# Tokenizer phase: norm-estimate work for the next channel set moved to another PSUM bank and interleaved per chain across the Tensor, Scalar and Vector engines

A Trainium2 kernel in raw Bass, reviewed for correctness before it was run.

## The reference

~~~python
import numpy as np
import jax
import jax.numpy as jnp
def _softmax(x, axis=-1):
    return jax.nn.softmax(x, axis=axis)
def _gelu(x):
    return jax.nn.gelu(x, approximate=True)
def _silu(x):
    return jax.nn.silu(x)
def _sigmoid(x):
    return jax.nn.sigmoid(x)
def _layernorm(x, axis=-1, eps=1e-05):
    m = jnp.mean(x, axis=axis, keepdims=True)
    v = jnp.var(x, axis=axis, keepdims=True)
    return (x - m) / jnp.sqrt(v + eps)
def _scatter_add(tgt, idx, src, axis=0):
    return tgt.at[idx].add(src)
def _segment_sum(src, seg, n):
    return jax.ops.segment_sum(src, seg, n)
kernel_name = 'mk_vit_tower_cls_d1_tok_img2048_r4_b93541'
def setup_inputs(seed: int=0):
    np.random.seed(seed)
    _w = jnp.asarray
    def _rec_inputs():
        import jax
        import jax.numpy as jnp
        _rk = jax.random.key(seed)
        x = -0.0043416 + 0.998921 * jax.random.normal(jax.random.fold_in(_rk, 1), (64, 64, 64, 2), jnp.float32)
        cls_tok = 0.02 * jax.random.normal(jax.random.fold_in(_rk, 5), (1, 1, 512), jnp.float32)
        return (x, cls_tok)
    x, cls_tok = _rec_inputs()
    def _L0_tok_setup():
        import jax, jax.numpy as jnp
        import numpy as np
        H, N, CH = (64, 64, 1)
        def _r2c(x):
            return x[..., 0] + 1j * x[..., 1]
        def _bilinear(dt, Ac, Bc):
            n = Ac.shape[-1]
            I = jnp.eye(n, dtype=Ac.dtype)
            half = (dt.astype(Ac.real.dtype) / 2)[:, None]
            A_back = I - half * Ac
            A_fwd = I + half * Ac
            dB = dt.astype(Ac.dtype) * jnp.linalg.solve(A_back, Bc[..., None])[..., 0]
            dA = jnp.linalg.solve(A_back, A_fwd)
            return (dA, dB)
        def _krylov(L, dA, dB):
            x = dB[..., None]
            A_ = dA
            while x.shape[-1] < L:
                x = jnp.concatenate([x, jnp.einsum('hnm,hml->hnl', A_, x)], axis=-1)
                A_ = A_ @ A_
            return x[..., :L]
        key = jax.random.key(seed)
        kA, kB, kC, kdt = jax.random.split(key, 4)
        M = jax.random.normal(kA, (H, N, N, 2), dtype=jnp.float32) / np.float32(np.sqrt(N))
        Mc = _r2c(M)
        Ac = 0.5 * (Mc - jnp.conjugate(jnp.swapaxes(Mc, -1, -2))) - 0.5 * jnp.eye(N, dtype=Mc.dtype)
        A = jnp.stack([Ac.real, Ac.imag], axis=-1)
        B = jax.random.normal(kB, (H, N, 2), dtype=jnp.float32)
        C = jax.random.normal(kC, (CH, H, N, 2), dtype=jnp.float32)
        log_dt = jax.random.uniform(kdt, (H, 1), dtype=jnp.float32, minval=np.float32(np.log(0.001)), maxval=np.float32(np.log(0.1)))
        return {'A': A, 'B': B, 'C': C, 'log_dt': log_dt, 'L': 512}
    _L0_tok_all = _L0_tok_setup()
    _L0_tok_in = {k: v for k, v in _L0_tok_all.items() if k in ('A', 'B', 'log_dt')}
    del _L0_tok_all
    def _L0_attn_setup():
        import jax, jax.numpy as jnp
        import numpy as np
        B, S, D, H = (4, 512, 512, 16)
        DK = D // H
        key = jax.random.key(seed)
        ks = jax.random.split(key, 9)
        def xavier(k, shape):
            fan_in, fan_out = (shape[1], shape[0])
            limit = (6.0 / (fan_in + fan_out)) ** 0.5
            return jax.random.uniform(k, shape, jnp.float32, -limit, limit)
        return {'x': jax.random.normal(ks[0], (B, S, D), jnp.float32), 'Wq': xavier(ks[1], (D, D)), 'bq': jnp.zeros((D,), jnp.float32), 'Wk': xavier(ks[2], (D, D)), 'bk': jnp.zeros((D,), jnp.float32), 'Wv': xavier(ks[3], (D, D)), 'bv': jnp.zeros((D,), jnp.float32), 'Wo': xavier(ks[4], (D, D)), 'bo': jnp.zeros((D,), jnp.float32)}
    _L0_attn_all = _L0_attn_setup()
    _L0_attn_in = {k: v for k, v in _L0_attn_all.items() if k in ('Wq', 'bq', 'Wk', 'bk', 'Wv', 'bv', 'Wo', 'bo')}
    del _L0_attn_all
    def _L0_ffn_setup():
        import jax, jax.numpy as jnp
        import numpy as np
        B, S, H, F, E, R, K = (2, 256, 512, 1792, 8, 32, 2)
        def _gather_slot(a_all, e):
            return jnp.take_along_axis(a_all, e[:, None, None], axis=1)[:, 0]
        key = jax.random.key(seed)
        ks = jax.random.split(key, 12)
        sc = 0.02
        n = lambda k, shape, s: jax.random.normal(k, shape, dtype=jnp.float32) * s
        return {'hidden_states': n(ks[0], (B, S, H), 1.0), 'Wg': n(ks[1], (E, H), sc), 'W1': n(ks[2], (F, H), sc), 'W2': n(ks[3], (H, F), sc), 'W3': n(ks[4], (F, H), sc), 'A1': n(ks[5], (E, R, H), sc), 'B1': n(ks[6], (E, F, R), sc), 'A2': n(ks[7], (E, R, F), sc), 'B2': n(ks[8], (E, H, R), sc), 'A3': n(ks[9], (E, R, H), sc), 'B3': n(ks[10], (E, F, R), sc)}
    _L0_ffn_all = _L0_ffn_setup()
    _L0_ffn_in = {k: v for k, v in _L0_ffn_all.items() if k in ('Wg', 'W1', 'W2', 'W3', 'A1', 'B1', 'A2', 'B2', 'A3', 'B3')}
    del _L0_ffn_all
    return {'x': x, 'cls_tok': cls_tok, 'L0_tok_A': _L0_tok_in['A'], 'L0_tok_B': _L0_tok_in['B'], 'L0_tok_log_dt': _L0_tok_in['log_dt'], 'L0_attn_Wq': _L0_attn_in['Wq'], 'L0_attn_bq': _L0_attn_in['bq'], 'L0_attn_Wk': _L0_attn_in['Wk'], 'L0_attn_bk': _L0_attn_in['bk'], 'L0_attn_Wv': _L0_attn_in['Wv'], 'L0_attn_bv': _L0_attn_in['bv'], 'L0_attn_Wo': _L0_attn_in['Wo'], 'L0_attn_bo': _L0_attn_in['bo'], 'L0_ffn_Wg': _L0_ffn_in['Wg'], 'L0_ffn_W1': _L0_ffn_in['W1'], 'L0_ffn_W2': _L0_ffn_in['W2'], 'L0_ffn_W3': _L0_ffn_in['W3'], 'L0_ffn_A1': _L0_ffn_in['A1'], 'L0_ffn_B1': _L0_ffn_in['B1'], 'L0_ffn_A2': _L0_ffn_in['A2'], 'L0_ffn_B2': _L0_ffn_in['B2'], 'L0_ffn_A3': _L0_ffn_in['A3'], 'L0_ffn_B3': _L0_ffn_in['B3']}
def reference(x, cls_tok, L0_tok_A, L0_tok_B, L0_tok_log_dt, L0_attn_Wq, L0_attn_bq, L0_attn_Wk, L0_attn_bk, L0_attn_Wv, L0_attn_bv, L0_attn_Wo, L0_attn_bo, L0_ffn_Wg, L0_ffn_W1, L0_ffn_W2, L0_ffn_W3, L0_ffn_A1, L0_ffn_B1, L0_ffn_A2, L0_ffn_B2, L0_ffn_A3, L0_ffn_B3):
    import jax
    import jax.numpy as jnp
    def _L0_tok_ref(A, B, C, log_dt, L):
        import jax, jax.numpy as jnp
        import numpy as np
        H, N, CH = (64, 64, 1)
        def _r2c(x):
            return x[..., 0] + 1j * x[..., 1]
        def _bilinear(dt, Ac, Bc):
            n = Ac.shape[-1]
            I = jnp.eye(n, dtype=Ac.dtype)
            half = (dt.astype(Ac.real.dtype) / 2)[:, None]
            A_back = I - half * Ac
            A_fwd = I + half * Ac
            dB = dt.astype(Ac.dtype) * jnp.linalg.solve(A_back, Bc[..., None])[..., 0]
            dA = jnp.linalg.solve(A_back, A_fwd)
            return (dA, dB)
        def _krylov(L, dA, dB):
            x = dB[..., None]
            A_ = dA
            while x.shape[-1] < L:
                x = jnp.concatenate([x, jnp.einsum('hnm,hml->hnl', A_, x)], axis=-1)
                A_ = A_ @ A_
            return x[..., :L]
        Ac, Bc, Cc = (_r2c(A), _r2c(B), _r2c(C))
        dt = jnp.exp(log_dt)
        dA, dB = _bilinear(dt, Ac, Bc)
        x = _krylov(L, dA, dB)
        k = jnp.einsum('chn,hnl->chl', Cc, x).real.astype(jnp.float32)
        return k
    def _L0_attn_ref(x, Wq, bq, Wk, bk, Wv, bv, Wo, bo):
        import jax, jax.numpy as jnp
        import numpy as np
        B, S, D, H = (4, 512, 512, 16)
        DK = D // H
        b, s, d = x.shape
        scale = DK ** 0.5
        def proj(W, bias):
            y = jnp.einsum('bsd,ed->bse', x, W) + bias
            return y.reshape(b, s, H, DK).transpose(0, 2, 1, 3)
        Q, K, V = (proj(Wq, bq), proj(Wk, bk), proj(Wv, bv))
        scores = jnp.einsum('bhqd,bhkd->bhqk', Q, K) / scale
        causal = jnp.triu(jnp.ones((s, s), dtype=bool), k=1)
        scores = jnp.where(causal[None, None], -jnp.inf, scores)
        attn = jax.nn.softmax(scores, axis=-1)
        ctx = jnp.einsum('bhqk,bhkd->bhqd', attn, V)
        ctx = ctx.transpose(0, 2, 1, 3).reshape(b, s, d)
        out = jnp.einsum('bsd,ed->bse', ctx, Wo) + bo
        return out
    def _L0_ffn_ref(hidden_states, Wg, W1, W2, W3, A1, B1, A2, B2, A3, B3):
        import jax, jax.numpy as jnp
        import numpy as np
        B, S, H, F, E, R, K = (2, 256, 512, 1792, 8, 32, 2)
        def _gather_slot(a_all, e):
            return jnp.take_along_axis(a_all, e[:, None, None], axis=1)[:, 0]
        b, s, h = hidden_states.shape
        x = hidden_states.reshape(-1, h)
        nE = Wg.shape[0]
        logits = x @ Wg.T
        probs = jax.nn.softmax(logits.astype(jnp.float32), axis=-1)
        rw, sel = jax.lax.top_k(probs, K)
        rw = (rw / rw.sum(axis=-1, keepdims=True)).astype(x.dtype)
        base1 = x @ W1.T
        base3 = x @ W3.T
        a1_all = jnp.einsum('th,erh->ter', x, A1)
        a3_all = jnp.einsum('th,erh->ter', x, A3)
        out = jnp.zeros_like(x)
        for k in range(K):
            e = sel[:, k]
            mask = jax.nn.one_hot(e, nE, dtype=x.dtype)
            a1 = _gather_slot(a1_all, e)
            a3 = _gather_slot(a3_all, e)
            lora1 = jnp.einsum('ter,efr->tf', mask[:, :, None] * a1[:, None, :], B1)
            lora3 = jnp.einsum('ter,efr->tf', mask[:, :, None] * a3[:, None, :], B3)
            x1 = base1 + lora1
            x3 = base3 + lora3
            x2 = jax.nn.silu(x1) * x3
            down = x2 @ W2.T
            a2_all = jnp.einsum('tf,erf->ter', x2, A2)
            a2 = _gather_slot(a2_all, e)
            lora2 = jnp.einsum('ter,ehr->th', mask[:, :, None] * a2[:, None, :], B2)
            out = out + (down + lora2) * rw[:, k:k + 1]
        return out.reshape(b, s, h)
    h = _L0_tok_ref(L0_tok_A, L0_tok_B, x, L0_tok_log_dt, 512)
    h = jnp.concatenate([jnp.broadcast_to(cls_tok, (h.shape[0], 1, h.shape[2])), h], axis=1)
    h = h + _L0_attn_ref(_layernorm(h, axis=-1), L0_attn_Wq, L0_attn_bq, L0_attn_Wk, L0_attn_bk, L0_attn_Wv, L0_attn_bv, L0_attn_Wo, L0_attn_bo)
    h = h + _L0_ffn_ref(_layernorm(h, axis=-1), L0_ffn_Wg, L0_ffn_W1, L0_ffn_W2, L0_ffn_W3, L0_ffn_A1, L0_ffn_B1, L0_ffn_A2, L0_ffn_B2, L0_ffn_A3, L0_ffn_B3)
    return h
_drawn_inputs = setup_inputs
def setup_inputs(seed=0):
    import zlib
    import numpy as np
    out = dict(_drawn_inputs(seed))
    spreads = {'L0_attn_bq': (0.0, 0.1),
     'L0_attn_bk': (0.0, 0.8),
     'L0_attn_bv': (0.0, 0.1),
     'L0_attn_bo': (0.0, 0.1)}
    factors = {'L0_ffn_A1': 3.625,
     'L0_ffn_B1': 3.597,
     'L0_ffn_A2': 3.623,
     'L0_ffn_B2': 3.647,
     'L0_ffn_A3': 3.539,
     'L0_ffn_B3': 3.531}
    for name, (base, spread) in spreads.items():
        noise = np.random.default_rng([zlib.crc32(name.encode()), seed]).standard_normal(out[name].shape)
        drawn = base * np.exp(spread * noise) if base else spread * noise
        out[name] = jnp.asarray(drawn.astype(out[name].dtype))
    for name, factor in factors.items():
        out[name] = (out[name] * factor).astype(out[name].dtype)
    return out
~~~

## The kernel before

This version passed the check below.

Parts that the change does not touch are left out, as marked.

~~~python
from contextlib import ExitStack
import concourse.bass as bass
from concourse import mybir
F32 = mybir.dt.float32
F16 = mybir.dt.float16
BF16 = mybir.dt.bfloat16
ACT = mybir.ActivationFunctionType
ALU = mybir.AluOpType
AX = mybir.AxisListType
P = 128
W_SCALE = 64.0
W_UNSCALE = 1.0 / W_SCALE
def tokenizer_phase(nc, arena, attn_w, attn_pair, spectra, kry_b, readout, log_dt, cls_rows, consts, tokens):
    eye32_d, eye16_d, two_eye_d, half_eye_d, ones16_d, ones32_d = consts
    H = spectra.shape[1]
    CHANNELS = readout.shape[2]
    L = tokens.shape[2]
    CHAINS, CH = 4, 4
    SET = CHAINS * CH
    SETS = H // SET
    COARSE = 5
    EXACT = 2
    LEVELS = L.bit_length() - 1
    with ExitStack() as ctx:
        def sb(name, shape, dt):
            return ctx.enter_context(nc.sbuf_tensor(name, shape, dt))
        def sem(name):
            return ctx.enter_context(nc.semaphore(name))
# ... lines 29 to 50 left out
        alpha = sb("alpha", [P, SET], F32)
        eye32 = sb("eye32", [P, P], F32)
        eye16 = sb("eye16", [P, P], F16)
        two_eye = sb("two_eye", [P, CH * P], F16)
        half_eye = sb("half_eye", [P, CH * P], F16)
        ones16 = sb("ones16", [P, P], F16)
        ones32 = sb("ones32", [P, P], F32)
        ps = ctx.enter_context(nc.psum_tensor("ps_tok", [P, 8, 512], F32))
        s_const = sem("a_const")
# ... lines 60 to 66 left out
        s_back = sem("a_back_ready")
        s_abs = sem("a_abs_ready")
        s_norm = sem("a_norms")
        s_diag = sem("a_diag")
        s_bcast = sem("a_bcast")
        s_rnorm = sem("a_row_norms")
        s_cmax = sem("a_column_norms")
        s_start = sem("a_start_ready")
# ... lines 75 to 78 left out
        s_attn = sem("a_attn_weight_loaded")
        s_ahi = sem("a_attn_high")
        s_alo = sem("a_attn_low")
        rounds = []
        for n in range(COARSE):
            rounds += [("corr16", n), ("inv16", n)]
        for n in range(EXACT):
            rounds += [("corr32", n), ("inv32", n)]
        rounds += [("transpose", -1), ("seed", 0)]
        for k in range(LEVELS - 1):
            rounds += [("square", k), ("transpose", k)]
        rounds += [("last_double", LEVELS - 1), ("read", 0), ("read", 1)]
        R = len(rounds)
        SPLITS = (3, 4, 5, 6)
        SUMS, FORMS = (2, 3, 4, 5), (3, 4, 5, 6)
        TURN_ROWS, SPREAD_ROWS, SUM_COLUMNS = LEVELS - 4, LEVELS - 3, LEVELS - 2
        BACK_READ = rounds.index(("corr32", EXACT - 1))
        NORM_STEPS = 2 + CHAINS
        def run_sets(eng, one_set):
            one_set(0, True, True)
            with eng.Fori(1, SETS - 1) as i:
                one_set(i, False, True)
            one_set(SETS - 1, False, False)
        def build_back(engine, wait, n):
            tt = engine.tensor_tensor
            wait(s_raw, n * 16 + 16)
            half = P // 2
            for lo, dt in ((0, signed_dt), (half, half_dt)):
                last = tt(minus_back[:, :, lo:lo + half], raw[:, :, lo:lo + half],
                          dt[:, bass.ds(n * SET, SET)].unsqueeze(2).broadcast_to([P, SET, half]), ALU.mult)
            last.then_inc(s_rawfree, 1)
            wait(s_rawfree, n + 1)
            tt(minus_back[:], minus_back[:], eye32[:].unsqueeze(1).broadcast_to([P, SET, P]),
               ALU.subtract).then_inc(s_back, 1)
        def bank(g, n):
            return ps[:, 2 * g + n, :]
        def bank4(g, n, m=P):
            return ps[:, 2 * g + n, 0:CH * m].rearrange("p (h m) -> p h m", m=m)
        def pairs(g, lo, hi):
            return ps[:, 2 * g:2 * g + 2, :].rearrange("p b (h m) -> p b h m", h=2)[:, :, :, lo:hi]
        def chain2(t, g):
            return chain(t, g).rearrange("p (b h) m -> p b h m", b=2)
        def chain(t, g):
            return t[:, CH * g:CH * g + CH, :]
        def copies(kind, k, g):
            if kind == "corr16":
                return [(chain(corr16, g), bank4(g, 0), 1.0)]
            if kind == "inv16":
                return [(chain(inv32 if k == COARSE - 1 else inv16, g), bank4(g, 1), 1.0)]
            if kind == "corr32":
                return [(chain(corr32, g), bank4(g, 0), 1.0)]
            if kind == "inv32":
                if k == EXACT - 1:
                    return [(chain(power, g), bank4(g, 1), 2.0)]
                return [(chain(inv32, g), bank4(g, 1), 1.0)]
            if kind == "transpose":
                return [(chain(power_t, g), bank4(g, 0), 1.0)]
            if kind == "seed":
                return [(krylov[:, CH * g:CH * g + CH, 0:1], bank4(g, 1, 1), 1.0)]
            if kind == "square":
                n = 1 << k
                return [(chain2(power, g), pairs(g, 0, P), 1.0),
# ... lines 141 to 146 left out
        with nc.Block() as block:
            @block.sync
            def _(sp):
# ... lines 150 to 156 left out
                sp.dma_start(tokens[:, 0, :], cls_rows).then_inc(s_cls, 16)
                sp.dma_start(attn_stage[:], attn_w[0]).then_inc(s_attn, 16)
                def store(i):
                    for k in range(2):
                        sp.wait_ge(s_act, i * (2 * R) + 2 * (R - 1 + k))
                        sp.wait_ge(s_vec, i * (2 * R) + 2 * (R - 1 + k))
                        for m in range(2):
                            sp.dma_start(tokens[:, bass.ds(i * SET + 1, SET), :]
                                         .rearrange("c (g h) l -> c g h l", h=CH)[:, :, 2 * k + m],
                                         rows.rearrange("c (g h) l -> c g h l", h=CH)[:, :, 2 * k + m]).then_inc(s_stored, 16)
                with sp.Fori(0, SETS - 1) as i:
                    sp.wait_ge(s_rawfree, i + 1)
                    sp.dma_start(raw[:], spectra[:, bass.ds((i + 1) * SET, SET), :]).then_inc(s_raw, 16)
                    sp.wait_ge(s_ahi, i * 4 + 4)
                    sp.wait_ge(s_alo, i * 4 + 4)
                    sp.dma_start(attn_stage[:], attn_w[bass.ds(i + 1, 1)].rearrange("a p k d -> p (a k) d")).then_inc(s_attn, 16)
                    store(i)
                    sp.dma_start(read_t[:], readout[:, bass.ds((i + 1) * SET, SET), :]).then_inc(s_read, 16)
                store(SETS - 1)
                sp.wait_ge(s_stored, 64 * SETS)
                sp.wait_ge(s_cls, 16)
            @block.gpsimd
            def _(pool):
                pool.wait_ge(s_const, 16 * 6)
                pool.wait_ge(s_dve, 3)
                def ahead(i):
                    pool.wait_ge(s_pe, i * (4 * R) + (4 * BACK_READ + CHAINS))
                    build_back(nc.gpsimd, pool.wait_ge, i + 1)
                ahead(0)
# ... lines 186 to 188 left out
            def _(act):
                def copy(out, src, scale):
                    return nc.scalar.activation(out, src, ACT.Copy, scale=scale)
                act.wait_ge(s_dt, 32)
                nc.scalar.activation(half_dt[:], half_dt[:], ACT.Exp).then_inc(s_dt, 1)
                def forms(n, g):
                    act.wait_ge(s_back, n + 1)
                    nc.scalar.activation(chain(corr16, g), chain(minus_back, g), ACT.Abs)
                    nc.scalar.activation(chain(minus_back16, g), chain(minus_back, g), ACT.Copy).then_inc(s_abs, 1)
                def one_set(i, first, nxt):
                    for s, (kind, k) in enumerate(rounds):
                        for g in (0, 2):
                            act.wait_ge(s_pe, i * (4 * R) + (4 * s + g + 1))
                            if kind == "read" and k == 0 and not first:
                                act.wait_ge(s_stored, i * 64)
                            for out, src, scale in copies(kind, k, g):
                                last = copy(out, src, scale)
                            last.then_inc(s_act, 1)
                        if kind == "square" and k in SPLITS:
                            r = SPLITS.index(k)
                            if r == 0:
                                act.wait_ge(s_attn, i * 16 + 16)
                            nc.scalar.activation(attn_hi[:, bass.ds(i, 1), r], attn_stage[:, r:r + 1], ACT.Copy,
                                                 scale=W_SCALE).then_inc(s_ahi, 1)
                        if nxt and kind == "square" and k in FORMS:
                            forms(i + 1, FORMS.index(k))
                for g in range(CHAINS):
                    forms(0, g)
                run_sets(act, one_set)
            @block.vector
            def _(dve):
                two_eyes = two_eye[:].rearrange("p (h m) -> p h m", m=P)
                def copy(kind, out, src, scale):
                    if kind in ("corr16", "corr32"):
                        return nc.vector.tensor_tensor(out, src, two_eyes, ALU.add)
                    if scale == 1.0:
                        return nc.vector.tensor_copy(out, src)
                    return nc.vector.tensor_scalar(out, src, scale, None, ALU.mult)
                dve.wait_ge(s_dt, 33)
                nc.vector.tensor_scalar(half_dt[:], half_dt[:], 0.5, None, ALU.mult).then_inc(s_dve, 1)
                dve.wait_ge(s_dve, 1)
                nc.vector.tensor_tensor(drive[:], drive[:], half_dt[:], ALU.mult).then_inc(s_dve, 1)
                half = P // 2
                nc.vector.tensor_copy(signed_dt[0:half], half_dt[0:half])
                nc.vector.tensor_scalar(signed_dt[half:P], half_dt[half:P], -1.0, None, ALU.mult).then_inc(s_dve, 1)
                dve.wait_ge(s_dve, 3)
                BEFORE, LINKS = 3, 4
                def link(ins, n, j):
                    ins.then_inc(s_dve, 1)
                    dve.wait_ge(s_dve, n * LINKS + (BEFORE + j))
                def row_sums(n, g):
                    dve.wait_ge(s_back, n + 1)
                    nc.vector.tensor_reduce(row_sum[:, CH * g:CH * g + CH], chain(minus_back, g), AX.X, ALU.add,
                                            apply_absolute_value=True).then_inc(s_norm, 1)
                def row_maxima(n):
                    dve.wait_ge(s_diag, n * NORM_STEPS + 1)
                    link(nc.vector.tensor_reduce(row_max[:], ps[0:SET, 1, 0:P], AX.X, ALU.max), n, 1)
                    nc.vector.tensor_scalar(row_diag[:], eye32[0:SET, 0:SET], row_max[:, 0:1], None,
                                            ALU.mult).then_inc(s_bcast, 1)
                def row_norms(n):
                    dve.wait_ge(s_diag, n * NORM_STEPS + 2)
                    nc.vector.tensor_copy(row_norm[:], ps[:, 3, 0:SET]).then_inc(s_rnorm, 1)
                def column_norms(n):
                    for g in range(CHAINS):
                        dve.wait_ge(s_diag, n * NORM_STEPS + (3 + g))
                        nc.vector.tensor_reduce(col_max[:, CH * g:CH * g + CH], bank4(g, 1), AX.X,
                                                ALU.max).then_inc(s_cmax, 1)
                def newton_start(n):
                    dve.wait_ge(s_rnorm, n + 1)
                    dve.wait_ge(s_cmax, n * CHAINS + CHAINS)
                    link(nc.vector.tensor_tensor(alpha[:], col_max[:], row_norm[:], ALU.mult), n, 2)
                    link(nc.vector.reciprocal(alpha[:], alpha[:]), n, 3)
                    link(nc.vector.tensor_scalar(alpha[:], alpha[:], -1.0, None, ALU.mult), n, 4)
                    nc.vector.tensor_tensor(inv16[:], minus_back[:],
                                            alpha[:].unsqueeze(2).broadcast_to([P, SET, P]),
                                            ALU.mult).then_inc(s_start, 1)
                def one_set(i, first, nxt):
                    for s, (kind, k) in enumerate(rounds):
                        for g in (1, 3):
                            dve.wait_ge(s_pe, i * (4 * R) + (4 * s + g + 1))
                            if kind == "read" and k == 0 and not first:
                                dve.wait_ge(s_stored, i * 64)
                            for out, src, scale in copies(kind, k, g):
                                last = copy(kind, out, src, scale)
                            last.then_inc(s_vec, 1)
                        if kind == "square" and k - 1 in SPLITS:
                            r = SPLITS.index(k - 1)
                            dve.wait_ge(s_ahi, i * 4 + (r + 1))
                            nc.vector.scalar_tensor_tensor(attn_lo[:, bass.ds(i, 1), r], attn_stage[:, r:r + 1],
                                                           W_SCALE, attn_hi[:, bass.ds(i, 1), r],
                                                           ALU.mult, ALU.subtract).then_inc(s_alo, 1)
                        if s == BACK_READ:
                            dve.wait_ge(s_read, i * 16 + 16)
                            nc.vector.tensor_scalar(read_t[64:P], read_t[64:P], -1.0, None, ALU.mult).then_inc(s_neg, 1)
                        if not nxt:
                            continue
                        if kind == "square" and k in SUMS:
                            row_sums(i + 1, SUMS.index(k))
                        if (kind, k) == ("transpose", TURN_ROWS):
                            row_maxima(i + 1)
                        if (kind, k) == ("transpose", SPREAD_ROWS):
                            row_norms(i + 1)
                        if (kind, k) == ("transpose", SUM_COLUMNS):
                            column_norms(i + 1)
                        if kind == "last_double":
                            newton_start(i + 1)
                dve.wait_ge(s_raw, 16)
                dve.wait_ge(s_const, 16 * 6)
                build_back(nc.vector, dve.wait_ge, 0)
                for g in range(CHAINS):
                    row_sums(0, g)
                row_maxima(0)
                row_norms(0)
                column_norms(0)
                newton_start(0)
                run_sets(dve, one_set)
            @block.tensor
            def _(pe):
                mm = nc.tensor.matmul
                pe.wait_ge(s_const, 16 * 6)
                def turn_rows(n):
                    pe.wait_ge(s_norm, n * CHAINS + CHAINS)
                    nc.tensor.transpose(ps[0:SET, 1, 0:P], row_sum[:], eye32[:]).then_inc(s_diag, 1)
                def spread_rows(n):
                    pe.wait_ge(s_bcast, n + 1)
                    mm(ps[:, 3, 0:SET], ones32[0:SET, :], row_diag[:], start=True, stop=True).then_inc(s_diag, 1)
                def sum_columns(n):
                    pe.wait_ge(s_abs, n * CHAINS + CHAINS)
                    pe.wait_ge(s_rnorm, n + 1)
                    for g in range(CHAINS):
                        mm(bank(g, 1), ones16[:], chain(corr16, g), start=True, stop=True).then_inc(s_diag, 1)
                def one_set(i, first, nxt):
                    pe.wait_ge(s_start, i + 1)
                    for s, (kind, k) in enumerate(rounds):
                        if (kind, k) == ("read", 0):
                            pe.wait_ge(s_neg, i + 1)
                        for g in range(CHAINS):
                            if s:
                                pe.wait_ge(s_vec if g % 2 else s_act, i * (2 * R) + (2 * (s - 1) + g // 2 + 1))
                            elif not first:
                                pe.wait_ge(s_vec if g % 2 else s_act, i * (2 * R) + (g // 2 - 1))
                            if nxt and (kind, k, g) == ("square", TURN_ROWS + 1, 0):
                                pe.wait_ge(s_bcast, i + 2)
                            if nxt and (kind, k, g) == ("square", SPREAD_ROWS + 1, 1):
                                pe.wait_ge(s_rnorm, i + 2)
                            if nxt and kind == "last_double":
                                pe.wait_ge(s_cmax, i * CHAINS + (CHAINS + g + 1))
                            hs = range(CH * g, CH * g + CH)
                            if kind in ("corr16", "corr32"):
                                x, b = (inv16, minus_back16) if kind == "corr16" else (inv32, minus_back)
                                add = g % 2 == 0
                                if add:
                                    mm(bank(g, 0), eye16[:], two_eye[:], start=True, stop=False)
                                for j, h in enumerate(hs):
                                    last = mm(bank4(g, 0)[:, j], x[:, h], b[:, h], start=not add,
                                              stop=not add or j == CH - 1)
                            elif kind in ("inv16", "inv32"):
                                x, c = (inv16, corr16) if kind == "inv16" else (inv32, corr32)
                                final = kind == "inv32" and k == EXACT - 1
                                if final:
                                    mm(bank(g, 1), eye16[:], half_eye[:], start=True, stop=False)
                                for j, h in enumerate(hs):
                                    last = mm(bank4(g, 1)[:, j], c[:, h], x[:, h], start=not final, stop=not final or j == CH - 1)
                            elif kind == "transpose":
                                for j, h in enumerate(hs):
                                    last = nc.tensor.transpose(bank4(g, 0)[:, j], power[:, h], eye32[:])
                            elif kind == "seed":
                                b = drive[:, bass.ds(i * SET + CH * g, CH)]
                                mm(bank(g, 1)[:, 0:CH], eye32[:], b, start=True, stop=False)
                                for j, h in enumerate(hs):
                                    last = mm(bank(g, 1)[:, j:j + 1], power_t[:, h],
                                              drive[:, bass.ds(i * SET + h, 1)], start=False, stop=j == CH - 1)
                            elif kind == "square":
                                n = 1 << k
                                for j, h in enumerate(hs):
                                    last = mm(pairs(g, 0, P + n)[:, j // 2, j % 2], power_t[:, h], wide[:, h, 0:P + n],
                                              start=True, stop=True)
                            elif kind == "last_double":
                                n = 1 << k
                                for j, h in enumerate(hs):
                                    last = mm(bank(g, j // 2)[:, (j % 2) * n:(j % 2 + 1) * n], power_t[:, h],
                                              krylov[:, h, 0:n], start=True, stop=True)
                            else:
                                for m in range(2):
                                    h = CH * g + 2 * k + m
                                    last = mm(bank(g, m)[0:CHANNELS], read_t[:, h], krylov[:, h, :], start=True,
                                              stop=True)
                            last.then_inc(s_pe, 1)
                        if nxt and (kind, k) == ("transpose", TURN_ROWS):
                            turn_rows(i + 1)
                        if nxt and (kind, k) == ("transpose", SPREAD_ROWS):
                            spread_rows(i + 1)
                        if nxt and (kind, k) == ("transpose", SUM_COLUMNS):
                            sum_columns(i + 1)
                turn_rows(0)
                spread_rows(0)
                sum_columns(0)
                run_sets(pe, one_set)
def attention_phase(nc, attn_pair, ffn_w, ffn_pair, biases, consts, tokens, mixed):
    eye32_d, eye_bf_d, causal_d, own_head_d = consts
    IMAGES, S, D = tokens.shape
    HEADS, DK = 16, 32
    QB = 4
    QUADS = IMAGES // QB
    T = QB * S
    KT = D // P
    G = P // DK
    EPS = 1e-5
    with ExitStack() as ctx:
        def sb(name, shape, dt):
            return ctx.enter_context(nc.sbuf_tensor(name, shape, dt))
        def sem(name):
            return ctx.enter_context(nc.semaphore(name))
        w_hi, w_lo = attn_pair
        f_hi, f_lo = ffn_pair
        PART = f_hi.shape[1] // QUADS
        stage = sb("b_stage", [P, PART], F32)
        bias = sb("bias", [P, 4, KT], F32)
        eye32 = sb("b_eye32", [P, P], F32)
        own_head = sb("own_head", [P, G], F32)
        eye_bf = sb("b_eye_bf", [S, S], BF16)
# ... lines 410 to 436 left out
        ps = ctx.enter_context(nc.psum_tensor("ps_attn", [P, 8, 512], F32))
        SCORES, CTX, WORK = 0, 4, 5
# ... lines 439 to 463 left out
        KINDS = {"xt": "AD", "ct": "AD", "q": "A", "k": "A", "v": "A", "vt": "D", "wo": "A", "ot": "D"}
# ... lines 465 to 468 left out
        HEAVY = ("q", "k", "v", "wo")
        SLOTS = {}
        SOURCE = {"v": "xt", "vt": "v", "wo": "ct", "ot": "wo"}
        BANK = {}
# ... lines 473 to 497 left out
        START = [("xt", 0), ("v", 0), ("k", 0), ("vt", 0), ("q", 0), ("xt", 1)]
        FINISH = [("ct", QUADS - 1), ("wo", QUADS - 1), ("ot", QUADS - 1)]
# ... lines 500 to 511 left out
        with nc.Block() as block:
            @block.sync
            def _(sp):
                sp.dma_start(rows[:], tokens[0:QB].rearrange("b s d -> s b d")).then_inc(s_rows, 16)
                sp.dma_start(eye32[:], eye32_d).then_inc(s_const, 16)
                sp.dma_start(eye_bf[:], eye_bf_d).then_inc(s_const, 16)
                sp.dma_start(own_head[:], own_head_d).then_inc(s_const, 16)
# ... lines 519 to 521 left out
                def load_part(n):
                    sp.wait_ge(s_fhi, n)
                    sp.wait_ge(s_flo, n)
                    sp.dma_start(stage[:], ffn_w[:, bass.ds(n * PART, PART)]).then_inc(s_part, 16)
                def store(n):
                    sp.wait_ge(s_copy["ot", "D"], count(n, 3, 4))
                    sp.dma_start(mixed[bass.ds(n * QB, QB)].rearrange("b s d -> s b d"), resid[:]).then_inc(s_stored, 16)
                def load_resid(n):
                    sp.dma_start(resid[:], tokens[bass.ds(n * QB, QB)].rearrange("b s d -> s b d")).then_inc(s_resid, 16)
                def load_rows(n):
                    sp.wait_ge(s_normed, count(n - 1, 3, 4))
                    sp.dma_start(rows[:], tokens[bass.ds(n * QB, QB)].rearrange("b s d -> s b d")).then_inc(s_rows, 16)
                load_resid(0)
                load_rows(1)
# ... lines 536 to 551 left out
            def _(pool):
# ... lines 553 to 558 left out
                def quad(q, par, prev, nxt, nxt2):
                    pool.wait_ge(s_copy["k", "A"], count(q, 3, 4))
                    for b in range(QB):
# ... lines 562 to 564 left out
                        mine = own_head[:].unsqueeze(1).unsqueeze(3).broadcast_to([P, KT, G, S])
                        nc.gpsimd.tensor_tensor(k_diag[:], keys, mine, ALU.mult).then_inc(s_diag, 1)
                        if nxt2 and b == 2:
                            root(q + 2)
# ... lines 569 to 573 left out
            def _(act):
# ... lines 575 to 597 left out
                def quad(q, par, prev, nxt, nxt2):
                    for b in range(QB):
# ... lines 600 to 608 left out
                        if b == 2:
                            act.wait_ge(s_part, q * 16 + 16)
                            nc.scalar.activation(f_hi[:, bass.ds(q * PART, PART)], stage[:], ACT.Copy,
                                                 scale=W_SCALE).then_inc(s_fhi, 1)
                run_quads(act, prologue, quad, lambda: fill(whole(FINISH), 0, True))
            @block.vector
            def _(dve):
# ... lines 616 to 654 left out
                def ln_rows(n, bs):
                    if bs[0] == 0:
                        dve.wait_ge(s_rstd, n + 1)
                    for b in bs:
                        nc.vector.tensor_scalar(normed[:, b], rows[:, b], mean[:, b:b + 1], rstd[:, b:b + 1],
                                                ALU.subtract, ALU.mult).then_inc(s_normed, 1)
                def prologue():
                    for n in range(2):
# ... lines 663 to 668 left out
                def quad(q, par, prev, nxt, nxt2):
                    for b in range(QB):
                        dve.wait_ge(s_scores, count(q, b, QB))
                        scores = ps[0:S, SCORES:SCORES + KT, 0:G * S].rearrange("p t (g k) -> p t g k", g=G)
                        nc.vector.tensor_reduce(top[:], scores, AX.X, ALU.max).then_inc(s_top, 1)
                        dve.wait_ge(s_top, count(q, b, QB))
                        nc.vector.tensor_tensor(probs[:], scores, top[:].unsqueeze(3).broadcast_to([S, KT, G, S]),
                                                ALU.subtract).then_inc(s_shift, 1)
                        fill(units(f"A{b}", q, prev, nxt, nxt2), par)
                        dve.wait_ge(s_exp, count(q, b, QB))
                        nc.vector.tensor_reduce(sums[:], probs[:], AX.X, ALU.add).then_inc(s_sums, 1)
                        dve.wait_ge(s_pt, count(q, b, QB))
                        nc.vector.tensor_copy(probs_t[:, 2:4], ps[0:S, SCORES + 2:SCORES + 4, 0:G * S]
# ... lines 682 to 687 left out
                        if b == 3:
                            dve.wait_ge(s_fhi, q + 1)
                            nc.vector.scalar_tensor_tensor(f_lo[:, bass.ds(q * PART, PART)], stage[:], W_SCALE,
                                                           f_hi[:, bass.ds(q * PART, PART)], ALU.mult,
                                                           ALU.subtract).then_inc(s_flo, 1)
                        dve.wait_ge(s_sums, count(q, b, QB))
                        nc.vector.reciprocal(recip[:].rearrange("p (t g) -> p t g", g=G),
# ... lines 695 to 703 left out
            def _(pe):
# ... lines 705 to 757 left out
                def quad(q, par, prev, nxt, nxt2):
# ... lines 759 to 765 left out
                    for b in range(QB):
# ... lines 767 to 769 left out
                        for t in range(KT):
                            mm(ps[0:S, SCORES + t, 0:G * S], eye_bf[:], causal[:], start=True, stop=False)
                        pe.wait_ge(s_diag, count(q, b, QB))
                        for t in range(KT):
                            last = mm(ps[0:S, SCORES + t, 0:G * S], q_t[:, par, t, b * S:(b + 1) * S],
# ... lines 775 to 794 left out
def expert_phase(nc, weights, ready_pair, consts, mixed, out):
    eye32_d, iota_d, select_d = consts
    TOKENS, D = mixed.shape
    E, R = 8, 32
    ER = E * R
    F = 1792
    KT, FT, ET = D // P, F // P, ER // P
    PAIRS = FT // 2
    T = 208
    BLOCKS = TOKENS // T
    TR = 104
    TT = T // TR
    EPS = 1e-5
    BIG = 3e38
    HEAD = 2 * KT * ER + KT * E
    PAIR = 2 * KT * 2 * P + 2 * ET * 2 * P + 2 * ER
    W2_AT = HEAD + PAIRS * PAIR
    B2_AT = W2_AT + FT * D
    WIDTH = B2_AT + ET * D
    PC = PAIR // 4
    READY = ready_pair[0].shape[1]
    READY_PAIRS = (READY - HEAD) // PAIR
    assert READY == HEAD + READY_PAIRS * PAIR
    CHUNKS = [(HEAD + PC * c, PC) for c in range(4 * READY_PAIRS, 4 * PAIRS)] \
        + [(W2_AT + PC * c, PC) for c in range(8)] + [(B2_AT + D * t, D) for t in range(ET)]
    STAGE = max(w for _, w in CHUNKS)
    STAGES = 4
    assert W2_AT + 8 * PC == B2_AT and weights.shape[1] == WIDTH
    with ExitStack() as ctx:
        def sb(name, shape, dt):
            return ctx.enter_context(nc.sbuf_tensor(name, shape, dt))
        def sem(name):
            return ctx.enter_context(nc.semaphore(name))
# ... lines 828 to 875 left out
        ps = ctx.enter_context(nc.psum_tensor("ps_ffn", [P, 8, 512], F32))
# ... lines 877 to 891 left out
        S = {n: sem("f_" + n) for n in names}
# ... lines 893 to 917 left out
        with nc.Block() as block:
# ... lines 919 to 960 left out
            def _(act):
                cp = nc.scalar.activation
                def split(c):
                    start, width = CHUNKS[c]
                    act.wait_ge(s_wload[c % STAGES], 16 * (c // STAGES + 1))
                    cp(halves(start, width)[0], stage[:, c % STAGES, 0:width], ACT.Copy,
                       scale=W_SCALE).then_inc(S["whi"], 1)
                def route_copy(n):
                    act.wait_ge(S["rt"], at(n, 1, 0))
                    cp(route_hi[:], ps[0:32, 1, 0:T], ACT.Copy).then_inc(S["rhi"], 1)
                    act.wait_ge(S["expand"], at(n, 4, 1))
                    for m in range(2):
# ... lines 973 to 1027 left out
            def _(dve):
                tt, ts, stt = nc.vector.tensor_tensor, nc.vector.tensor_scalar, nc.vector.scalar_tensor_tensor
                ROUTER = 13
                def spread_e(small):
                    return small.unsqueeze(2).broadcast_to([TR, TT, E])
                def split(c):
                    start, width = CHUNKS[c]
                    dve.wait_ge(S["whi"], c + 1)
                    hi, lo = halves(start, width)
                    stt(lo, stage[:, c % STAGES, 0:width], W_SCALE, hi, ALU.mult, ALU.subtract).then_inc(S["wlo"], 1)
                def ln_stats(n):
                    dve.wait_ge(S["rows"], n * 16 + 16)
# ... lines 1040 to 1057 left out
                def x_low(n):
                    for u in range(2):
                        dve.wait_ge(S["xhi"], at(n, 2, u))
                        tt(x_lo[:, 2 * u:2 * u + 2], bank(2 + u), x_hi[:, 2 * u:2 * u + 2],
                           ALU.subtract).then_inc(S["xlo"], 1)
                def router(n):
                    count = [0]
                    def link(ins):
                        count[0] += 1
                        ins.then_inc(S["router"], 1)
# ... lines 1068 to 1077 left out
                    link(nc.vector.tensor_reduce(best2[:], logits2[:], AX.X, ALU.max))
                    tt(drop[:], best2[:], best[:], ALU.subtract).then_inc(S["drop"], 1)
                    link(tt(rank[:], logits2[:], spread_e(best2[:]), ALU.is_lt))
                    link(stt(rank[:], rank[:], float(E), iota[:], ALU.mult, ALU.add))
# ... lines 1082 to 1088 left out
                def route_low(n):
                    dve.wait_ge(S["rhi"], n + 1)
                    tt(route_lo[:], ps[0:32, 1, 0:T], route_hi[:], ALU.subtract).then_inc(S["rlo"], 1)
                def mask_low_rank(n):
                    dve.wait_ge(S["exp_act"], at(n, 2, 1))
                    for m in range(2):
                        dve.wait_ge(S["ahi"], at(n, 2, m))
                        stt(a_lo[:], bank(2 + m), W_UNSCALE, a_hi[:], ALU.mult, ALU.subtract).then_inc(S["alo"], 1)
                        dve.wait_ge(S["alo"], at(n, 2, m))
                        for slot in range(2):
# ... lines 1099 to 1101 left out
                def read_out(slot, n, p, first):
# ... lines 1103 to 1113 left out
                    dve.wait_ge(S["yhi"], at(n, 2 * PAIRS, k))
                    tt(y_lo[:, par, slot], dst, y_hi[:, par, slot], ALU.subtract).then_inc(S["ylo"], 1)
                    if slot:
                        tt(y1[:], y1[:], y0[:, 2 * par:2 * par + 2], ALU.add).then_inc(S["sum"], 1)
                        dve.wait_ge(S["shi"], at(n, PAIRS, p))
                        tt(sum_lo[:, 2 * p:2 * p + 2], y1[:], sum_hi[:, 2 * p:2 * p + 2],
                           ALU.subtract).then_inc(S["slo"], 1)
                def masked(n):
                    dve.wait_ge(S["acc1"], n + 1)
# ... lines 1123 to 1126 left out
                    dve.wait_ge(S["mhi"], n + 1)
                    tt(m_lo[:], m_32[:], m_hi[:], ALU.subtract).then_inc(S["mlo"], 1)
                def add_rows(n):
                    dve.wait_ge(S["resid"], n * 16 + 16)
                    for u in range(TT):
                        dve.wait_ge(S["turned"], at(n, 2, u))
                        tt(resid[:, u], ps[0:TR, DOWN + u, :], resid[:, u], ALU.add).then_inc(S["added"], 1)
                def prologue():
                    dve.wait_ge(S["const"], 48)
# ... lines 1136 to 1317 left out
def build(nc, spectra, kry_b, readout, log_dt, cls_rows, eye32, eye16, two_eye, half_eye, ones16, ones32,
          w_attn, b_attn, eye_bf, causal, own_head,
          w_ffn, iota, select, out):
    tokens = nc.dram_tensor("tokens", (64, 65, 512), F32, kind="Internal").ap()
    mixed = nc.dram_tensor("mixed", (64, 65, 512), F32, kind="Internal").ap()
    READY = 2080 + 4 * 3584
    with nc.sbuf_tensor("arena", [P, READY], F32) as arena_t:
        arena = arena_t[:]
        ffn_pair = (arena[:, 0:READY // 2].bitcast(F16), arena[:, READY // 2:READY].bitcast(F16))
        with nc.sbuf_tensor("attn_hi", [P, 4, 4, 512], F16) as hi, nc.sbuf_tensor("attn_lo", [P, 4, 4, 512], F16) as lo:
# ... lines 1328 to 1333 left out
def kernel(**inputs):
# ... lines 1335 to 1339 left out
    A = a["L0_tok_A"]
# ... lines 1341 to 1365 left out
    arrays = {
# ... lines 1367 to 1373 left out
        "two_eye": np.tile(2 * np.eye(128, dtype=np.float16), (1, 4)),
        "half_eye": np.tile(-0.5 * np.eye(128, dtype=np.float16), (1, 4)),
# ... lines 1376 to 1380 left out
        "causal": np.tile(mask, (1, 4)),
# ... lines 1382 to 1388 left out
    for name, v in arrays.items():
        v = np.ascontiguousarray(v)
        feeds["in_" + name] = v
        aps.append(nc.dram_tensor("in_" + name, v.shape, mybir.dt.from_np(v.dtype), kind="ExternalInput").ap())
    aps.append(nc.dram_tensor("out", (64, 65, 512), F32, kind="ExternalOutput").ap())
# ... lines 1394 to 1396 left out
~~~

## The change

The tokenizer prepares the next set's Newton start (row norms, column norms, starting inverse) while the current set's rounds are still running. This version keeps the row-norm scratch in the last chain's spare PSUM bank, so that only chain 3 must wait for it. The column sums, their maxima, the absolute-value forms and the low halves of the attention weights are issued between chains instead of after a whole round. The aim is to shorten the stalls at the ends of rounds without changing any arithmetic.

~~~diff
--- before.py
+++ after.py
@@ -92,8 +92,9 @@
         SPLITS = (3, 4, 5, 6)
         SUMS, FORMS = (2, 3, 4, 5), (3, 4, 5, 6)
         TURN_ROWS, SPREAD_ROWS, SUM_COLUMNS = LEVELS - 4, LEVELS - 3, LEVELS - 2
         BACK_READ = rounds.index(("corr32", EXACT - 1))
+        NORM_BANK = 2 * CHAINS - 1
         NORM_STEPS = 2 + CHAINS
         def run_sets(eng, one_set):
             one_set(0, True, True)
             with eng.Fori(1, SETS - 1) as i:
@@ -203,16 +204,16 @@
                                 act.wait_ge(s_stored, i * 64)
                             for out, src, scale in copies(kind, k, g):
                                 last = copy(out, src, scale)
                             last.then_inc(s_act, 1)
+                            if nxt and kind == "square" and k in FORMS and g == 0:
+                                forms(i + 1, FORMS.index(k))
                         if kind == "square" and k in SPLITS:
                             r = SPLITS.index(k)
                             if r == 0:
                                 act.wait_ge(s_attn, i * 16 + 16)
                             nc.scalar.activation(attn_hi[:, bass.ds(i, 1), r], attn_stage[:, r:r + 1], ACT.Copy,
                                                  scale=W_SCALE).then_inc(s_ahi, 1)
-                        if nxt and kind == "square" and k in FORMS:
-                            forms(i + 1, FORMS.index(k))
                 for g in range(CHAINS):
                     forms(0, g)
                 run_sets(act, one_set)
             @block.vector
@@ -241,16 +242,16 @@
                     nc.vector.tensor_reduce(row_sum[:, CH * g:CH * g + CH], chain(minus_back, g), AX.X, ALU.add,
                                             apply_absolute_value=True).then_inc(s_norm, 1)
                 def row_maxima(n):
                     dve.wait_ge(s_diag, n * NORM_STEPS + 1)
-                    link(nc.vector.tensor_reduce(row_max[:], ps[0:SET, 1, 0:P], AX.X, ALU.max), n, 1)
+                    link(nc.vector.tensor_reduce(row_max[:], ps[0:SET, NORM_BANK, 0:P], AX.X, ALU.max), n, 1)
                     nc.vector.tensor_scalar(row_diag[:], eye32[0:SET, 0:SET], row_max[:, 0:1], None,
                                             ALU.mult).then_inc(s_bcast, 1)
                 def row_norms(n):
                     dve.wait_ge(s_diag, n * NORM_STEPS + 2)
-                    nc.vector.tensor_copy(row_norm[:], ps[:, 3, 0:SET]).then_inc(s_rnorm, 1)
-                def column_norms(n):
-                    for g in range(CHAINS):
+                    nc.vector.tensor_copy(row_norm[:], ps[:, NORM_BANK, 0:SET]).then_inc(s_rnorm, 1)
+                def column_norms(n, chains):
+                    for g in chains:
                         dve.wait_ge(s_diag, n * NORM_STEPS + (3 + g))
                         nc.vector.tensor_reduce(col_max[:, CH * g:CH * g + CH], bank4(g, 1), AX.X,
                                                 ALU.max).then_inc(s_cmax, 1)
                 def newton_start(n):
@@ -270,14 +271,16 @@
                                 dve.wait_ge(s_stored, i * 64)
                             for out, src, scale in copies(kind, k, g):
                                 last = copy(kind, out, src, scale)
                             last.then_inc(s_vec, 1)
-                        if kind == "square" and k - 1 in SPLITS:
-                            r = SPLITS.index(k - 1)
-                            dve.wait_ge(s_ahi, i * 4 + (r + 1))
-                            nc.vector.scalar_tensor_tensor(attn_lo[:, bass.ds(i, 1), r], attn_stage[:, r:r + 1],
-                                                           W_SCALE, attn_hi[:, bass.ds(i, 1), r],
-                                                           ALU.mult, ALU.subtract).then_inc(s_alo, 1)
+                            if kind == "square" and k - 1 in SPLITS and g == 1:
+                                r = SPLITS.index(k - 1)
+                                dve.wait_ge(s_ahi, i * 4 + (r + 1))
+                                nc.vector.scalar_tensor_tensor(attn_lo[:, bass.ds(i, 1), r], attn_stage[:, r:r + 1],
+                                                               W_SCALE, attn_hi[:, bass.ds(i, 1), r],
+                                                               ALU.mult, ALU.subtract).then_inc(s_alo, 1)
+                            if nxt and (kind, k) == ("transpose", SUM_COLUMNS):
+                                column_norms(i + 1, (g - 1, g))
                         if s == BACK_READ:
                             dve.wait_ge(s_read, i * 16 + 16)
                             nc.vector.tensor_scalar(read_t[64:P], read_t[64:P], -1.0, None, ALU.mult).then_inc(s_neg, 1)
                         if not nxt:
@@ -287,10 +290,8 @@
                         if (kind, k) == ("transpose", TURN_ROWS):
                             row_maxima(i + 1)
                         if (kind, k) == ("transpose", SPREAD_ROWS):
                             row_norms(i + 1)
-                        if (kind, k) == ("transpose", SUM_COLUMNS):
-                            column_norms(i + 1)
                         if kind == "last_double":
                             newton_start(i + 1)
                 dve.wait_ge(s_raw, 16)
                 dve.wait_ge(s_const, 16 * 6)
@@ -298,26 +299,26 @@
                 for g in range(CHAINS):
                     row_sums(0, g)
                 row_maxima(0)
                 row_norms(0)
-                column_norms(0)
+                column_norms(0, range(CHAINS))
                 newton_start(0)
                 run_sets(dve, one_set)
             @block.tensor
             def _(pe):
                 mm = nc.tensor.matmul
                 pe.wait_ge(s_const, 16 * 6)
                 def turn_rows(n):
                     pe.wait_ge(s_norm, n * CHAINS + CHAINS)
-                    nc.tensor.transpose(ps[0:SET, 1, 0:P], row_sum[:], eye32[:]).then_inc(s_diag, 1)
+                    nc.tensor.transpose(ps[0:SET, NORM_BANK, 0:P], row_sum[:], eye32[:]).then_inc(s_diag, 1)
                 def spread_rows(n):
                     pe.wait_ge(s_bcast, n + 1)
-                    mm(ps[:, 3, 0:SET], ones32[0:SET, :], row_diag[:], start=True, stop=True).then_inc(s_diag, 1)
-                def sum_columns(n):
-                    pe.wait_ge(s_abs, n * CHAINS + CHAINS)
-                    pe.wait_ge(s_rnorm, n + 1)
-                    for g in range(CHAINS):
-                        mm(bank(g, 1), ones16[:], chain(corr16, g), start=True, stop=True).then_inc(s_diag, 1)
+                    mm(ps[:, NORM_BANK, 0:SET], ones32[0:SET, :], row_diag[:], start=True, stop=True).then_inc(s_diag, 1)
+                def sum_columns(n, g):
+                    if g == 0:
+                        pe.wait_ge(s_abs, n * CHAINS + CHAINS)
+                        pe.wait_ge(s_rnorm, n + 1)
+                    mm(bank(g, 1), ones16[:], chain(corr16, g), start=True, stop=True).then_inc(s_diag, 1)
                 def one_set(i, first, nxt):
                     pe.wait_ge(s_start, i + 1)
                     for s, (kind, k) in enumerate(rounds):
                         if (kind, k) == ("read", 0):
@@ -326,11 +327,11 @@
                             if s:
                                 pe.wait_ge(s_vec if g % 2 else s_act, i * (2 * R) + (2 * (s - 1) + g // 2 + 1))
                             elif not first:
                                 pe.wait_ge(s_vec if g % 2 else s_act, i * (2 * R) + (g // 2 - 1))
-                            if nxt and (kind, k, g) == ("square", TURN_ROWS + 1, 0):
+                            if nxt and (kind, k, g) == ("square", TURN_ROWS + 1, CHAINS - 1):
                                 pe.wait_ge(s_bcast, i + 2)
-                            if nxt and (kind, k, g) == ("square", SPREAD_ROWS + 1, 1):
+                            if nxt and (kind, k, g) == ("square", SPREAD_ROWS + 1, CHAINS - 1):
                                 pe.wait_ge(s_rnorm, i + 2)
                             if nxt and kind == "last_double":
                                 pe.wait_ge(s_cmax, i * CHAINS + (CHAINS + g + 1))
                             hs = range(CH * g, CH * g + CH)
@@ -373,17 +374,18 @@
                                     h = CH * g + 2 * k + m
                                     last = mm(bank(g, m)[0:CHANNELS], read_t[:, h], krylov[:, h, :], start=True,
                                               stop=True)
                             last.then_inc(s_pe, 1)
+                            if nxt and (kind, k) == ("transpose", SUM_COLUMNS):
+                                sum_columns(i + 1, g)
                         if nxt and (kind, k) == ("transpose", TURN_ROWS):
                             turn_rows(i + 1)
                         if nxt and (kind, k) == ("transpose", SPREAD_ROWS):
                             spread_rows(i + 1)
-                        if nxt and (kind, k) == ("transpose", SUM_COLUMNS):
-                            sum_columns(i + 1)
                 turn_rows(0)
                 spread_rows(0)
-                sum_columns(0)
+                for g in range(CHAINS):
+                    sum_columns(0, g)
                 run_sets(pe, one_set)
 def attention_phase(nc, attn_pair, ffn_w, ffn_pair, biases, consts, tokens, mixed):
     eye32_d, eye_bf_d, causal_d, own_head_d = consts
     IMAGES, S, D = tokens.shape
~~~

## The check

The check is the build for the chip, then a run in the instruction-level simulator with its race detector on. The run must end, and the outputs must be finite and agree with the reference within bounds. The ways it can end:

A. it passes
B. a data race: two accesses to the same memory (SBUF, PSUM or DRAM) that nothing orders, a PSUM bank conflict among them
C. a semaphore race: a wait that different increments can meet, or an increment or clear that is not ordered with a wait and can change what the wait sees
D. deadlock or hang: instructions wait on each other for ever, whether the build finds the cycle, the simulator stops, or the run times out
E. NaN or inf turns up in an output or on the way
F. wrong values: finite, but they differ from the reference by more than the check allows
G. a read of memory that was never written or still holds another tile's data, or an access out of bounds
H. the build refuses the kernel: no space, an operand or instruction that the hardware rules do not allow, or a check of the builder such as low-precision accumulation
I. the chip stops the program with an error

## The review, before the run

Constants: LEVELS = 9, R = 35, CHAINS = 4, NORM_STEPS = 6 and NORM_BANK = 7. TURN_ROWS, SPREAD_ROWS and SUM_COLUMNS are transposes 5, 6 and 7. Bank 7 is `bank(3, 1)`, which Vector drains and which transpose rounds leave free (`bank4(g, 0)`).

**Bank 7, row sums.** `turn_rows(i + 1)` follows transpose 5 of chain 3. There PE has waited for s_vec ≥ i·2R + 2(s−1) + 2, the end of Vector's chain-3 copies of square 5, so the old contents are drained. `row_maxima` reads the bank, `link` waits for that reduce, and the next instruction raises s_bcast. The next writer is square 6 chain 3, guarded by `("square", TURN_ROWS + 1, CHAINS - 1)` with s_bcast ≥ i + 2. For n = i + 1 that is exactly the increment needed. Dropping the wait at chain 0 is safe because bank 1 no longer holds scratch.

**Bank 7, spread.** `spread_rows` follows transpose 6, whose chain-3 wait covers the square 6 copies. `row_norms` reads it and raises s_rnorm. Square 7 chain 3 waits for s_rnorm ≥ i + 2.

**Prologue.** Turn and spread now share one bank. `spread_rows(0)` waits for s_bcast ≥ 1, which comes after the reduce. `sum_columns(0, 0)` waits for s_rnorm ≥ 1 before any column sum, so `sum_columns(0, 3)` cannot overwrite an unread norm. s_start orders round 0 after `column_norms(0, range(CHAINS))`.

**Column sums per chain.** PE order is T0 S0 T1 S1 T2 S2 T3 S3. Each S_g writes `bank(g, 1)`, last read by the square 7 copies of chain g, and T_g has just waited for those copies. `last_double` of chain g overwrites the bank only after s_cmax ≥ 4(i+1) + g + 1. Vector raises s_cmax in the order 0, 1, 2, 3, because its pairs are (0, 1) and then (2, 3). s_diag counts 1, 2, then 3 to 6 per set, matching `n * NORM_STEPS + (3 + g)`.

**Bank conflicts.** The Trainium skill's PSUM page makes any two engines in one bank and quadrant at once an error. In transpose 7, Scalar reads banks 0 and 4. Vector reads 2 and 6 for copies and 1, 3, 5, 7 for norms. PE fills other banks, or these ones under the waits above. No unordered pair is left.

**Written bits.** Every moved product is a transpose or `start=True, stop=True`. No accumulation group is open in bank 7 or in any odd bank at those points.

**Forms.** Scalar now writes corr16 and minus_back16 after its chain-0 copy. Their last PE readers were the coarse rounds, long before square 3. All four s_abs increments precede T7, because PE's square 7 chain 0 needs Scalar past square 6. s_back depends on Pool, which needs only round 12 and the raw load. Neither depends on Scalar's chain 2.

**Low weight halves.** After chain 1 of square k, Vector waits for Scalar's split at the end of square k−1. That needs PE's square k−1 chain 2, already issued because Vector has finished chain 3 of that round. There is no cycle. SP still reloads `attn_stage` only after s_ahi and s_alo reach 4i + 4. The block sits outside the `nxt` test, so the last set still writes its low halves.

**Deadlock.** T2 needs only Scalar's square 7 copy and T3 only Vector's, both before Vector's new s_diag waits. The chain-3 waits for s_bcast and s_rnorm need only PE work already issued.

**Counts over trips.** Sets 0 to 2 prepare n = 1 to 3, and set 3 prepares nothing. No semaphore gains or loses an increment, and each moved one keeps its single issuing engine.

**Numerics and shapes.** Operands and formulas are unchanged. The inner loop in `column_norms` has its own `g`.

Least trusted: bank 7 between `turn_rows` and square 6 chain 3, where one wait protects the scratch. The numbers close it.

A 92%, B 3%, C 1%, D 2%, E 0.5%, F 0.7%, G 0.3%, H 0.4%, I 0.1%.
Forecast: A

## The result

The version passed the check.

## Why

The version passed. No run above leaves a wait out, so what follows is a reading of the code; the broken variants are not run.

**Bank 7 belongs to the chain that waits.** `NORM_BANK = 2 * CHAINS - 1` is 7, which is `bank(3, 1)`. Transpose rounds write `bank4(g, 0)`, so chain 3 touches bank 6 there and bank 7 is free. `turn_rows(i + 1)` follows transpose 5 (round 27) of chain 3, which waited for s_vec ≥ 70i + 54, the end of Vector's square 5 copies.

The next write to bank 7 is square 6 chain 3, through `pairs(g, 0, P + n)`. The line `("square", TURN_ROWS + 1, CHAINS - 1)` makes it wait for `pe.wait_ge(s_bcast, i + 2)`. The prologue gives one increment, so i + 2 is the one for n = i + 1. That increment comes after `link` has waited for the reduce that reads the bank.

`spread_rows` repeats the pattern one level later. Square 7 chain 3 waits for s_rnorm ≥ i + 2, which the copy out of bank 7 raises.

The guards could move to chain 3 only because the bank moved too. With guards at chain 3 and scratch still in bank 1, square 6 chain 0 could overwrite the row sums under Vector's reduce. The opposite mix would keep the order but make earlier chains wait, because waits at chains 0 and 1 also precede chain 3.

**Prologue.** Both scratch uses now share one bank. `spread_rows(0)` waits for s_bcast ≥ 1. `sum_columns(0, 0)` waits for s_rnorm ≥ 1, and PE issues in order, so `sum_columns(0, 3)` overwrites bank 7 only after the norms are copied.

**Column sums borrow the transpose's wait.** `sum_columns(i + 1, g)` has no drain wait for its bank. It is safe because it stands after transpose 7 of chain g, which has waited for that chain's square 7 copies. Placed before that wait, it could write a bank still being read.

The reuse is closed by `pe.wait_ge(s_cmax, i * CHAINS + (CHAINS + g + 1))`. In set 0 chain 0 needs 5, the prologue gives 4, and the first reduce for set 1 gives 5. Vector's pairs (0, 1) and (2, 3) keep the increments in chain order. Passing only chain g would add two per set instead of four, and PE would stop at chain 2.

**No cycle in Vector's new waits.** After its chain-1 copy Vector waits for the sums of chains 0 and 1, which PE issues right after the transposes of those two chains. After chain 3 it waits for those of 2 and 3. None needs a later Vector step.

**Forms and weight halves.** `forms` now follows Scalar's chain-0 copy. Its targets were last read by PE in the coarse rounds, and s_back depends on Pool and the raw load. PE needs all four s_abs only at the first column sum, after square 6.

The low-half wait is already met. PE's square k chain 0 needed Scalar's transpose k−1 chain 0, which follows the split in Scalar's order. The condition `g == 1` keeps one s_alo increment per round. Without it SP's `s_alo` wait could be met early and `attn_stage` reloaded too soon.

**Not settled.** The result gives no timing, so any gain is unmeasured. Some copy lists (lines 141 to 146) are left out; the reading assumes that a chain's last copy is its last bank read.

## On a chip

The Trainium skill's PSUM page says that two engines in one bank and quadrant at once raise an error and spoil data. By the code, bank 7 and the column-sum banks are separated by semaphore waits rather than by timing, so the reading should carry over. No chip run is shown.

## The review in hindsight

The review was right. Its deciding step was to pair the new bank with the chain that writes it next: "The next writer is square 6 chain 3, guarded by `("square", TURN_ROWS + 1, CHAINS - 1)` with s_bcast ≥ i + 2." It checked that i + 2 is the increment for n = i + 1, repeated the test for the spread, and covered the prologue, where one bank now serves both uses. It also saw that "T_g has just waited for those copies", which is the only wait that covers the drain of the odd bank before the column sum writes it.

One argument could have been tighter. For the low halves it showed that the PE work before Scalar's split has already been issued, and did not mention the split's s_attn wait. Following PE's square k chain 0 back to Scalar's transpose k−1 copy shows more: the split has already finished when Vector reaches the wait. The conclusion is the same.

## What to carry to other kernels

When scratch moves to another PSUM bank, check that the bank's last reader has finished before the scratch is written, find which work unit next writes that bank, and check that the guard stands at or before that unit. Work the wait value out with real numbers, the prologue's increment included. When work is split into pieces issued between units, look for waits that each piece borrows from its neighbour, and check that every increment still happens once and in the order the waits assume.
